# A change to a kernel

A Trainium2 kernel in raw Bass. Each change is traced through the code before it is run; then its result is given, and at the end why.

## The inputs

The reference program's inputs, by name, type and shape:

~~~text
L0_attn_x: float32 [16, 512, 128]
L0_attn_Wq: float32 [128, 128]
L0_attn_bq: float32 [128]
L0_attn_Wk: float32 [128, 128]
L0_attn_bk: float32 [128]
L0_attn_Wv: float32 [128, 128]
L0_attn_bv: float32 [128]
L0_attn_Wo: float32 [128, 128]
L0_attn_bo: float32 [128]
L0_ffn_shared_up: float32 [2, 64, 128]
L0_ffn_shared_down: float32 [2, 128, 64]
L0_ffn_routed_up: float32 [16, 64, 128]
L0_ffn_routed_down: float32 [16, 128, 64]
L0_ffn_router_w: float32 [16, 128]
L1_attn_qw: float16 [128, 128]
L1_attn_kw: float16 [128, 128]
L1_attn_vw: float16 [128, 128]
L1_attn_ow: float16 [128, 128]
L1_ffn_router_w: float32 [128, 8]
L1_ffn_router_b: float32 [8]
L1_ffn_w1: float32 [8, 128, 1024]
L1_ffn_w2: float32 [8, 512, 128]
~~~

## The kernel

This version passes the check below. Parts that the changes do not touch are left out, as marked.

~~~python
from contextlib import ExitStack
import numpy as np
import concourse.bass as bass
from concourse import mybir
ALU = mybir.AluOpType
ACT = mybir.ActivationFunctionType
F32 = mybir.dt.float32
F16 = mybir.dt.float16
BF16 = mybir.dt.bfloat16
I32 = mybir.dt.int32
U32 = mybir.dt.uint32
AX_X = mybir.AxisListType.X
P = 128
B, L, D = 16, 512, 128
NT = L // P
H, HD = 16, 8
G = H // 4
MROW = 4 * HD
HP = H // 2
NR0, TOPK, ED = 16, 4, 64
NC = 1 + NR0 * ED // P
KVW = 2 * D + 1 + NR0
E1, F1 = 8, 512
FC = F1 // P
CAP = B * L + P
NTILE = B * NT + E1
RING = 4
SL = 5
U = 4
NTAB = NTILE + U
# ... lines 31 to 35 left out
SCALE = float(np.sqrt(np.float16(D)))
K_ID, K_NEG, K_BD, K_TRI, K_ONE, K_SINB, K_COSB, K_RC, K_RS, K_SC, K_BH, K_T, K_E, K_J, K_EYE = range(15)
WIDTHS = [P, 4 * P, P, P, P, L, L, L, L, 2 * NT, H, NT, 3 * E1 + 1, NTAB, P // 2]
KO = np.concatenate([[0], np.cumsum(WIDTHS)]).astype(int)
def constants():
    f = np.float32
    t = np.zeros((P, int(KO[-1])), f)
# ... lines 43 to 53 left out
    put(K_T, i[:, None] + P * np.arange(NT)[None, :])
# ... lines 55 to 65 left out
    put(K_E, np.concatenate([np.arange(E1) * CAP, E1 - np.arange(E1), np.arange(E1 + 1)])[None, :].astype(f))
# ... lines 67 to 72 left out
SLOTS = [[(0, 0, 0, 0), (1, 1, 0, 0)], [(0, 2, 0, 0), (1, 3, 0, 0)],
# ... lines 74 to 77 left out
NS = SL * G
VALUES = {1: (0, 1), 3: (2, 3), 4: (4,)}
def valued(n):
    return 3 * (n // SL) + (1, 1, 2, 2, 3)[n % SL]
BEGIN = {"gated": 1}
VALUED = [u for u in range(NS) if u % SL in VALUES]
def placed(**places):
    return [(at, name, VALUED[k] if name == "value" else k + BEGIN.get(name, 0)) for name, ats in places.items()
            for k, at in enumerate(ats)]
FIRST = placed(
# ... lines 88 to 97 left out
    gT=[-40.05],
    at0T=[-39.05])
SECOND = placed(
    down=[-34.9, -33.5, -33.2, -30.9, -30.85, -30.2, -29.3, -28.65, -27.8],
    gated=[-36.55, -35, -34.1, -33.5, -33.05, -32.45, -29.9, -28.6],
    x1=[-27.4],
# ... lines 104 to 107 left out
    parts=[-23.55, -22.35],
    relay=[-20],
# ... lines 110 to 113 left out
    ranks=[-17.05],
    sort=[-18.25, -17.5, -14.95, -13.45])
ATTENTION = placed(
    score=[0, 0.1, 1.45, 3.05, 7.4, 8.2, 9.25, 10.3, 12.35, 13.05, 13.85, 14.05, 14.6, 14.7, 15.2, 15.35, 15.75,
           16.1, 16.95, 19.25],
    max=[-7.8, -7.8, -7.75, -3.6, -2.85, -2.05, 0.4, 0.75, 1.2, 1.35, 3.45, 4.1, 4.85, 4.9, 5.25, 5.9, 7.1, 8.3, 9.3,
         10.35],
    mparts=[-2.85, 3.3, 8.15, 10.35],
    mrows=[-0.85, 5.2, 10.4, 12.1],
    value=[1.45, 7.5, 9.7, 12.65, 13.95, 14.35, 14.95, 15.65, 17, 19.2, 20.15, 20.2],
    sums=[14.4, 20.45],
# ... lines 125 to 130 stand in the diff
def tile(n):
    return TILE0 + STEP * n
LAST += [(tile(n) + 0.05, "load", n + U) for n in range(NTILE)]
LAST += [(tile(n - 1) - 0.5, "staged", n) for n in range(NTILE)] + [(tile(n - 1) + 0.3, "rows", n) for n in range(NTILE)]
LAST += [(tile(n - 1) - 0.15, "turned", n) for n in range(NTILE)] + [(tile(n), "hidden", n) for n in range(NTILE)]
LAST += [(tile(n + 1) + 0.15, "outputs", n) for n in range(NTILE)]
NBETWEEN = sum(tile(n) < max(at for at, *_ in ATTENTION) + 2 * STEP for n in range(NTILE))
# ... lines 138 to 143 stand in the diff
    "gT": ("gT", 1), "at0T": ("at0T", 1), "x1": ("x1", 1), "xnT1": ("xl", 1), "logits": ("logits", 1),
    "rope": ("rope", 2), "v": ("vst", 1), "heads": ("heads", 2), "ranks": ("base", 1), "mrows": ("mrow", G), "mT": ("mT", 1), "out": ("x2", 1),
}
TWO = ("attn0", "rope")
def banks(order):
    turns, free, held = [5, 6, 7], [None] * 8, None
    work, snext = {}, 0
    def take():
        at = turns.pop(0)
        if at == held:
            turns.append(at)
            at = turns.pop(0)
        turns.append(at)
        return at
    for stage in order:
        name, b, i = stage
        if name in ("max", "score"):
            work[stage] = [(snext, free[snext])]
            free[snext] = ("max", b * G * NU + i + 1) if name == "max" else ("exp", b * NS + i + 1)
# ... lines 163 to 166 left out
        if name == "down" and i == 0:
            held = take()
            work[stage] = [(held, free[held])]
        if name == "down" and i == NC - 1:
            free[held], held = ("yT", b + 1), None
        if name in FREED:
            sem, per = FREED[name]
            work[stage] = []
            for _ in range(2 if name in TWO else 1):
                at = take()
                work[stage].append((at, free[at]))
                free[at] = sem, b * per + i + 1
        if name == "turned":
            if i == 0:
                turns = [7]
            at = take() if i < NBETWEEN else 2
            work[stage] = [(at, free[at])]
            free[at] = "xsT", i + 1
        if name == "hidden":
            at = 5 if i < NBETWEEN or i % 2 else 0
            work[stage] = [(at, free[at])]
            free[at] = free[at + 1] = "glu", i + 1
        if name == "outputs":
            at = take() if i < NBETWEEN else 3 + i % 2
            work[stage] = [(at, free[at])]
            free[at] = "ycopy", i + 1
    return work
def once(names):
    return names.split()
SEMS = once(
    "xnT0_mm kvr_mm up_mm q_mm kv_mm attn0_mm gT_mm at0T_mm downs y_mm xnT1_mm logits_mm qk_mm v_mm ranks_mm "
# ... lines 198 to 207 stand in the diff
    m = Memory()
    def sb(name, shape, dt=F32, where=ctx):
        return where.enter_context(nc.sbuf_tensor(name, shape, dt))
    m.X = sb("X", [P, B * NT, D])
# ... lines 212 to 225 stand in the diff
    m.negb = sb("negb", [P, 2, 2, P], BF16)
    m.nm = sb("nm", [P, 2, NT, 4])
    m.mt = sb("mt", [P, 2, NT, 2, P], F16)
    m.nms = sb("nms", [P, NT, 2, 2])
    m.oT = sb("oT", [P, L])
    m.rsum = sb("rsum", [P, NT, 8])
# ... lines 232 to 235 left out
    m.share = early[:, NC * L:]
    m.w1 = early[:, 0:E1 * 2 * F1]
    m.kvr = m.share[:, 0:NT * KVW].rearrange("p (t c) -> p t c", t=NT)
    m.ks = m.share[:, NT * KVW:NT * KVW + 2 * L].rearrange("p (t s d) -> p t s d", t=NT, s=2)
    m.qs = m.share[:, NT * KVW + 2 * L:NT * KVW + 4 * L].rearrange("p (s l) -> p s l", s=2)
    m.gates = m.share.rearrange("p (c l) -> p c l", c=NC - 1)
    with ExitStack() as side:
# ... lines 243 to 252 left out
        m.rw1 = sb("rw1", [P, E1], where=side)
        m.rb1 = sb("rb1", [P, E1], where=side)
        m.trib = sb("trib", [P, P], BF16, side)
        m.oneb = sb("oneb", [P, P], BF16, side)
        m.neghalf = sb("neghalf", [P, NT], where=side)
        m.st = sb("st", [P, 2, NT, 6], where=side)
# ... lines 259 to 265 stand in the diff
        m.kvm = sb("kvm", [P, 2, D + H], where=side)
        m.den = sb("den", [P, NT, H], where=side)
        m.rden = sb("rden", [P, NT, H], where=side)
        m.parts = sb("parts", [P, 2, L], F16, side)
        m.at0 = sb("at0", [P, NT, H, HD], where=side)
        m.at0T = sb("at0T", [P, L], where=side)
# ... lines 272 to 278 left out
        m.gT = m.yT[0:NR0, :]
        m.xh, m.xl = m.parts[:, 0, :], m.parts[:, 1, :]
# ... lines 281 to 285 left out
        m.e1 = sb("e1", [P, NT, E1], where=side)
        m.p1 = sb("p1", [P, NT, E1], where=side)
        m.oh = sb("oh", [P, NT, E1], where=side)
        m.ohb = sb("ohb", [P, NT, E1], BF16, side)
        m.rk = sb("rk", [P, NT, E1], where=side)
        m.slotu = sb("slotu", [P, NT], U32, side)
# ... lines 292 to 303 stand in the diff
    m.ja, m.jb = both[:, 0], both[:, 1]
    m.tanh = sb("tanh", [P, 2, F1])
    m.act1 = sb("act1", [P, 2, F1])
    m.ysb = sb("ysb", [P, U, D])
# ... lines 308 to 324 stand in the diff
    def bank(stage, n=0):
        i, freed = work[stage][n]
        if freed:
            pe.wait_ge(s[freed[0]], freed[1])
        return m.PS[:, i, :]
    def turn(ps, src, done):
        for t in range(NT):
            ins = pe.transpose(ps[:, t * P:(t + 1) * P], src(t), ident)
        ins.then_inc(s[done], 1)
    def xnT0(b, i):
        pe.wait_ge(s["norm0"], b + 1)
        turn(bank(("xnT0", b, i)), lambda t: m.xn[0][:, t, :], "xnT0_mm")
# ... lines 337 to 339 left out
        ps = bank(("kvr", b, t))
# ... lines 341 to 344 left out
        ps = bank(("up", b, c))
# ... lines 346 to 348 left out
        ps = bank(("q", b, i))
# ... lines 350 to 352 left out
        ps = bank(("kv", b, i))
# ... lines 354 to 358 left out
    def attn0(b, i):
        pe.wait_ge(s["kv"], b + 1)
        pe.wait_ge(s["qs"], b + 1)
        got = [bank(("attn0", b, i), n) for n in range(2)]
        for t in range(NT):
            for sc in range(2):
                ins = pe.matmul(got[t // 2][:, t % 2 * 256:t % 2 * 256 + D + H], m.qs[:, sc, t * P:(t + 1) * P],
                                m.kvm[:, sc, :], start=(sc == 0), stop=(sc == 1))
        ins.then_inc(s["attn0_mm"], 1)
    def gT(b, i):
        pe.wait_ge(s["gate"], b + 1)
        ps = bank(("gT", b, i))
# ... lines 371 to 376 left out
    def down(b, c):
# ... lines 378 to 381 left out
        else:
            pe.wait_ge(s["gated"], b * (NC - 1) + c)
# ... lines 384 to 386 left out
    def x1(b, i):
        pe.wait_ge(s["yT"], b + 1)
        turn(bank(("x1", b, i)), lambda t: m.yT[:, t * P:(t + 1) * P], "y_mm")
    def xnT1(b, i):
        pe.wait_ge(s["norm1"], b + 1)
        turn(bank(("xnT1", b, i)), lambda t: m.xn[1][:, t, 0:D], "xnT1_mm")
    def logits(b, i):
        pe.wait_ge(s["xh"], b + 1)
        ps = bank(("logits", b, i))
# ... lines 396 to 406 left out
        ps = bank(("v", b, i))
# ... lines 408 to 412 left out
    def ranks(b, i):
        pe.wait_ge(s["onehot"], b + 1)
        ps = bank(("ranks", b, i))
# ... lines 416 to 422 left out
    def score_banks(stage):
        i, freed = work[stage][0]
# ... lines 425 to 427 left out
    def head(tensor, b, h, columns):
        at = 64 * (h % 2)
        return tensor[b % 2][at:at + MROW + 2, h // 2, columns]
    def masks(ps, places, side, done):
        for half in range(2):
            for k in range(2):
                first, last = places[k][0] // P, places[k][-1] // P
                o = ps[:, k, :].rearrange("p (a c) -> p a c", c=P)[:, first:last + 1:max(last - first, 1), 64 * half:64 * half + 64]
                rows = slice(64 * k, 64 * k + 64)
                ins = pe.matmul(o, m.negb[rows, side, half, :],
                                m.eyeb[rows, :].unsqueeze(1).to_broadcast([64, len(places[k]), 64]),
                                start=False, stop=(half == 1), skip_group_check=True)
        ins.then_inc(s[done], 1)
    def maxima(b, i):
        g, n = divmod(i, NU)
        if i == 0:
            pe.wait_ge(s["d_relayed"], 16 * 10 * (b + 1))
        ps = score_banks(("max", b, i))
# ... lines 446 to 449 left out
        masks(ps, [[o + qt * P for bank, _, qt, o in MAXIMA[n] if bank == k] for k in range(2)], 1, "max_mm")
    def mrows(b, g):
        pe.wait_ge(s["mparts"], b * G + g + 1)
        ps = bank(("mrows", b, g)).bitcast(F16)
# ... lines 454 to 461 left out
        ps = score_banks(("score", b, u))
# ... lines 463 to 467 left out
    def value(b, u):
        g = u // SL
        pe.wait_ge(s["kept"], b * NS + u + 1)
# ... lines 471 to 475 left out
        parts = [(n, *part) for n in VALUES[u % SL] for part in SLOTS[n]]
        for n, k, j, kt, o in sorted(parts, key=lambda part: part[3]):
            r = (b * NS + g * SL + n) % RING
# ... lines 479 to 482 left out
    def heads(b, i):
        pe.wait_ge(s["oT"], 2 * b + i + 1)
        turn(bank(("heads", b, i)), lambda t: m.oT[:, t * P:(t + 1) * P], "oT_mm")
    def mT(b, i):
        pe.wait_ge(s["heads"], 2 * (b + 1))
# ... lines 488 to 490 left out
        ps = bank(("out", b, i))
# ... lines 492 to 494 left out
    def turned(_, n):
        pe.wait_ge(s[f"d_xs{n % U}"], 16 * (n // U + 1))
        ps = bank(("turned", 0, n))
        pe.transpose(ps[:, 0:P], m.xsb[:, n % U, 0:D], ident).then_inc(s["xsT_mm"], 1)
    def hidden(_, n):
        pe.wait_ge(s["staged"], n + 1)
        pe.wait_ge(s["xsT"], n + 1)
        bank(("hidden", 0, n))
        at = work[("hidden", 0, n)][0][0]
        for i in range(2 * FC):
            ins = pe.matmul(m.PS[:, at + i // FC, i % FC * P:(i % FC + 1) * P], m.w1s[:, n % WS, i * P:(i + 1) * P],
                            m.xsT[:, n % 2, :], start=True, stop=True)
        ins.then_inc(s["h_mm"], 1)
    def outputs(_, n):
        if n == 0:
            pe.wait_ge(s["d_w2"], 16)
        off = pe.value_load(m.ji[0:1, 1, n:n + 1], min_val=0, max_val=(E1 - 1) * FC * D)
        pe.wait_ge(s["glu"], n + 1)
        ps = bank(("outputs", 0, n))
        for c in range(FC):
            ins = pe.matmul(ps[:, 0:D], m.act1[:, n % 2, c * P:(c + 1) * P], m.w2[:, bass.ds(off + c * D, D)],
                            start=(c == 0), stop=(c == FC - 1))
        ins.then_inc(s["yo_mm"], 1)
    share = dict(xnT0=xnT0, kvr=kvr, up=up, q=q, kv=kv, attn0=attn0, gT=gT, at0T=at0T, down=down, x1=x1, xnT1=xnT1,
                 logits=logits, rope=rope, v=v, ranks=ranks, max=maxima, mrows=mrows, score=scores, value=value,
                 heads=heads, mT=mT, out=out, turned=turned, hidden=hidden, outputs=outputs)
    pe.wait_ge(s["d_w"], 16 * NW)
    pe.wait_ge(s["casts"], 1)
    for name, b, i in order:
        if name in share:
            share[name](b, i)
def scalar_program(nc, m, s, order, work):
    act = nc.scalar
    def wk(stage, n=0):
        return m.PS[:, work[stage][n][0], :]
    def xnT0(b, i):
        act.wait_ge(s["xnT0_mm"], b + 1)
        act.copy(m.xnT[0][:, :], wk(("xnT0", b, i))).then_inc(s["xnT0"], 1)
    def up(b, c):
# ... lines 534 to 536 left out
        act.activation(m.hid[:, c, :], wk(("up", b, c)), ACT.Gelu).then_inc(s["up"], 1)
    def q(b, i):
        act.wait_ge(s["q_mm"], b + 1)
        if b:
            act.wait_ge(s["qs"], b)
        act.activation(m.qT[:, :], wk(("q", b, i)), ACT.Relu, bias=m.cols[:, 0:1]).then_inc(s["q"], 1)
# ... lines 543 to 545 left out
    def gT(b, i):
# ... lines 547 to 549 left out
        act.copy(m.gT, wk(("gT", b, i))[0:NR0, :]).then_inc(s["gT"], 1)
    def at0T(b, i):
        act.wait_ge(s["at0T_mm"], b + 1)
        act.copy(m.at0T[:, :], wk(("at0T", b, i))).then_inc(s["at0T"], 1)
    def down(b, c):
        if c == NC - 1:
            act.wait_ge(s["downs"], b + 1)
            act.wait_ge(s["d_gate"], 16 * (b + 1))
            act.activation(m.yT[:, :], wk(("down", b, 0)), ACT.Identity, bias=m.cols[:, 1:2]).then_inc(s["yT"], 1)
    def xnT1(b, i):
        act.wait_ge(s["xnT1_mm"], b + 1)
        ps = wk(("xnT1", b, i))
        act.copy(m.xh, ps)
        act.copy(m.xnT[1][:, :], ps).then_inc(s["xh"], 1)
    def parts(b, n):
        act.wait_ge(s["rotated"], 2 * b + n + 1)
        if b:
            act.wait_ge(s["d_relay" + "qk"[n]], 16 * (2 + n) * b)
        act.copy(m.qkh[:, n, :], m.ra[:, :]).then_inc(s["high"], 1)
    def v(b, i):
# ... lines 570 to 572 left out
        for half in range(2):
            src = wk(("v", b, i)).rearrange("p (t h d) -> p t h d", d=32, t=NT)[:, :, half::2, :]
            to = m.vst[b % 2][:, :, :, 16 * half:16 * half + HD].rearrange("p t (g j) d -> p t g j d", j=4)
            ins = act.copy(to[:, :, half::2, :, :], src.rearrange("p t g (j d) -> p t g j d", d=HD))
# ... lines 577 to 580 left out
    def mrows(b, g):
        act.wait_ge(s["m_mm"], b * G + g + 1)
        ps = wk(("mrows", b, g)).bitcast(F16).rearrange("p (x l) -> p x l", x=2)
        for k in range(2):
            at = 64 * k + MROW
            ins = act.copy(m.qp[b % 2][at:at + 2, 2 * g:2 * g + 2, :], ps[at:at + 2, :, :])
        ins.then_inc(s["mrow"], 1)
    def scores(b, u):
        n = b * NS + u
# ... lines 590 to 595 left out
    def sums(b, i):
# ... lines 597 to 599 left out
        act.copy(m.oT[:, :], m.PS[:, m.PV, :]).then_inc(s["oT"], 1)
    def mT(b, i):
        act.wait_ge(s["mT_mm"], b + 1)
        act.copy(m.mT[:, :], wk(("mT", b, i))).then_inc(s["mT"], 1)
    def staged(_, n):
        if n == 0:
            act.wait_ge(s["tables"], 1)
            act.wait_ge(s["d_w1"], 16)
# ... lines 608 to 610 left out
        act.copy(m.w1s[:, n % WS, :], m.w1[:, bass.ds(off, 2 * F1)]).then_inc(s["staged"], 1)
    def turned(_, n):
        act.wait_ge(s["xsT_mm"], n + 1)
        if n >= 2:
            act.wait_ge(s["h_mm"], n - 1)
        act.copy(m.xsT[:, n % 2, :], wk(("turned", 0, n))[:, 0:P]).then_inc(s["xsT"], 1)
    def hidden(_, n):
        act.wait_ge(s["h_mm"], n + 1)
# ... lines 619 to 631 stand in the diff
    act.copy(m.negb[:, :, :, :], const(m, K_NEG).rearrange("p (s h c) -> p s h c", s=2, h=2))
    act.copy(m.trib[:, :], const(m, K_TRI))
    act.copy(m.oneb[:, :], const(m, K_ONE))
    act.copy(m.wo1[:, :], m.o16[:, :]).then_inc(s["casts"], 1)
    act.wait_ge(s["fills"], 3)
    for name, b, i in order:
        if name in share:
            share[name](b, i)
def vector_program(nc, m, s, order, work):
    dve = nc.vector
    chain = [0]
    def wk(stage, n=0):
        return m.PS[:, work[stage][n][0], :]
    def alone():
        dve.sem_inc(s["junk"], 1)
    def then(ins):
        chain[0] += 1
        ins.then_inc(s["chain"], 1)
        dve.wait_ge(s["chain"], chain[0])
    def stats(n, b):
        xt = m.X[:, b * NT:(b + 1) * NT, :]
        alone()
        for t in range(NT):
            ins = dve.bn_stats(m.st[:, n, t, :], xt[:, t, :])
        then(ins)
        alone()
# ... lines 658 to 660 left out
    def normalize(n, b):
        xt = m.X[:, b * NT:(b + 1) * NT, :]
        dve.wait_ge(s[f"rstd{n}"], b + 1)
        for t in range(NT):
            ins = dve.tensor_scalar(m.xn[n][:, t, 0:D], xt[:, t, :], m.mv[:, n, t, 0:1], m.rstd[:, n, t:t + 1],
                                    ALU.subtract, ALU.mult)
        ins.then_inc(s[f"norm{n}"], 1)
    def stats0(b, i):
        if b == 1:
            dve.wait_ge(s["d_restx"], 16)
# ... lines 671 to 675 left out
    def norm1(b, i):
        if b:
            dve.wait_ge(s["xnT1_mm"], b)
            dve.wait_ge(s["d_sorted"], 16 * NT * b)
        normalize(1, b)
    def kvr(b, t):
        dve.wait_ge(s["kvr_mm"], b * NT + t + 1)
        if t == 0 and b:
            dve.wait_ge(s["gated"], (NC - 1) * b)
        dve.tensor_tensor(m.kvr[:, t, :], wk(("kvr", b, t))[:, 0:KVW], m.bkv[:, :], ALU.add).then_inc(s["kvr"], 1)
        dve.wait_ge(s["kvr"], b * NT + t + 1)
        for sc in range(2):
            ins = dve.tensor_scalar(m.ks[:, t, sc, :], m.kvr[:, t, 0:D], 0.0,
                                    const(m, K_SC)[:, sc * NT + t:sc * NT + t + 1], ALU.max, ALU.mult)
        ins.then_inc(s["ks"], 1)
    def kv(b, i):
        dve.wait_ge(s["kv_mm"], b + 1)
        ps = wk(("kv", b, i))
        if b:
            dve.wait_ge(s["attn0_mm"], b)
        for sc in range(2):
            dve.tensor_tensor(m.kvm[:, sc, 0:D], ps[:, sc * 256:sc * 256 + D], const(m, K_BD), ALU.mult)
            ins = dve.tensor_scalar(m.kvm[:, sc, D:], const(m, K_BH), ps[:, sc * 256 + D:sc * 256 + D + 1], None, ALU.mult)
        ins.then_inc(s["kv"], 1)
    def shifted(src, width, ex, done):
        then(dve.tensor_reduce(m.sm[:, 0, :], src, AX_X, ALU.max))
        dve.tensor_tensor(ex, src, m.sm[:, 0, :].unsqueeze(2).to_broadcast([P, NT, width]),
                          ALU.subtract).then_inc(s[done], 1)
    def shares(ex, width, out):
        then(dve.tensor_reduce(m.sm[:, 1, :], ex, AX_X, ALU.add))
        then(dve.reciprocal(m.sm[:, 2, :], m.sm[:, 1, :]))
        return dve.tensor_tensor(out, ex, m.sm[:, 2, :].unsqueeze(2).to_broadcast([P, NT, width]), ALU.mult)
# ... lines 708 to 710 left out
    def gate(b, i):
        dve.wait_ge(s["e0"], b + 1)
        then(shares(m.e0[:, :, :], NR0, m.px[:, :, 0:NR0]))
        alone()
# ... lines 715 to 718 left out
        alone()
# ... lines 720 to 725 left out
    def attn0(b, i):
        got = [wk(("attn0", b, i), n) for n in range(2)]
# ... lines 728 to 735 left out
        for n in range(2):
            o = got[n].rearrange("p (t c) -> p t c", t=2)[:, :, 0:D].rearrange("p t (h d) -> p t h d", h=H)
            r = m.rden[:, 2 * n:2 * n + 2, :].unsqueeze(3).to_broadcast([P, 2, H, HD])
            ins = dve.tensor_tensor(m.at0[:, 2 * n:2 * n + 2, :, :], o, r, ALU.mult)
        ins.then_inc(s["at0"], 1)
    def x1(b, i):
        xt = m.X[:, b * NT:(b + 1) * NT, :]
        dve.wait_ge(s["y_mm"], b + 1)
        dve.tensor_tensor(xt, xt, wk(("x1", b, i)).rearrange("p (t d) -> p t d", t=NT), ALU.add).then_inc(s["x1"], 1)
    def stats1(b, i):
        dve.wait_ge(s["x1"], b + 1)
        stats(1, b)
    def xnT1(b, i):
        dve.wait_ge(s["xh"], b + 1)
        dve.tensor_tensor(m.xl, wk(("xnT1", b, i)), m.xh, ALU.subtract).then_inc(s["xl"], 1)
    def logits(b, i):
        dve.wait_ge(s["logits_mm"], b + 1)
        dve.tensor_tensor(m.lg1[:, :, :], wk(("logits", b, i))[:, 0:NT * E1].rearrange("p (t e) -> p t e", t=NT),
                          m.rb1[:, :].unsqueeze(1).to_broadcast([P, NT, E1]), ALU.add).then_inc(s["logits"], 1)
    def rope(b, n):
# ... lines 756 to 758 left out
        dve.tensor_tensor(m.ra[:, :], wk(("rope", b, n), 0), const(m, K_RC), ALU.mult)
        dve.wait_ge(s["qk_mm"], 2 * (2 * b + n) + 2)
        dve.tensor_tensor(m.rb[:, :], wk(("rope", b, n), 1), const(m, K_RS), ALU.mult).then_inc(s["rope"], 1)
    def parts(b, n):
        dve.wait_ge(s["high"], 2 * b + n + 1)
        if b:
            dve.wait_ge(s["d_relay" + "qk"[n]], 16 * (2 + n) * b)
        dve.tensor_tensor(m.qkl[:, n, :], m.ra[:, :], m.qkh[:, n, :], ALU.subtract).then_inc(s["low"], 1)
    def route1(b, i):
        dve.wait_ge(s["logits"], b + 1)
# ... lines 769 to 777 stand in the diff
        then(dve.tensor_tensor(m.rk[:, :, :], m.rk[:, :, :], desc, ALU.mult))
        then(dve.tensor_reduce(m.s1[:, 4, :], m.rk[:, :, :], AX_X, ALU.max))
        if b:
            dve.wait_ge(s["ranks_mm"], b)
        first = m.s1[:, 4, :].unsqueeze(2).to_broadcast([P, NT, E1])
        dve.tensor_tensor(m.ohb[:, :, :], first, desc, ALU.is_equal)
        dve.tensor_tensor(m.oh[:, :, :], first, desc, ALU.is_equal).then_inc(s["onehot"], 1)
    def ranks(b, i):
        ps = wk(("ranks", b, i))
        dve.wait_ge(s["ranks_mm"], b + 1)
        dve.wait_ge(s["onehot"], b + 1)
        then(dve.tensor_tensor(m.rk[:, :, :], ps[:, 0:NT * E1].rearrange("p (t e) -> p t e", t=NT),
                               m.base[:, :].unsqueeze(1).to_broadcast([P, NT, E1]), ALU.add))
        dve.tensor_tensor(m.base[:, :], m.base[:, :], ps[:, NT * E1:(NT + 1) * E1], ALU.add).then_inc(s["base"], 1)
        then(dve.tensor_tensor(m.rk[:, :, :], m.rk[:, :, :], m.oh[:, :, :], ALU.mult))
        dve.tensor_scalar(m.token[:, :], m.token[:, :], float(L), None, ALU.add)
        then(dve.tensor_reduce(m.s1[:, 2, :], m.rk[:, :, :], AX_X, ALU.add))
        if b:
            dve.wait_ge(s["d_sorted"], 16 * NT * b)
        dve.tensor_copy(m.xn[1][:, :, D], m.token[:, :])
        dve.tensor_copy(m.slotu[:, :], m.s1[:, 2, :]).then_inc(s["slots"], 1)
    def maxima(b, i):
        g, n = divmod(i, NU)
        bank = work[("max", b, i)][0][0]
        ps = m.PS[:, bank:bank + 2, :]
        nm = m.nm[:, g % 2, :, :]
        dve.wait_ge(s["max_mm"], b * G * NU + i + 1)
        if n < 2:
            dve.tensor_reduce(nm[:, 3, 2 * n:2 * n + 2], ps, AX_X, ALU.max, negate=True).then_inc(s["max"], 1)
        elif n < 4:
            dve.tensor_reduce(nm[:, 2, 2 * n - 4:2 * n - 2], ps[:, :, 0:3 * P], AX_X, ALU.max, negate=True)
            dve.tensor_reduce(nm[:, 0, 2 * n - 4:2 * n - 2], ps[:, :, 3 * P:], AX_X, ALU.max,
                              negate=True).then_inc(s["max"], 1)
        else:
            dve.tensor_reduce(nm[:, 1, :].rearrange("p (c k) -> p k c", k=2),
                              ps.rearrange("p k (c q) -> p k c q", c=2), AX_X, ALU.max,
                              negate=True).then_inc(s["max"], 1)
    def mparts(b, g):
# ... lines 816 to 821 left out
        dve.tensor_scalar(mt[:, :, :, :, MROW], nm, 1.0 / BIG, None, ALU.mult)
        then(dve.tensor_scalar(m.nms[:, :, :, :], nm, 1.0 / BIG, None, ALU.mult))
        dve.tensor_tensor(mt[:, :, :, :, MROW + 1], m.nms[:, :, :, :], mt[:, :, :, :, MROW],
                          ALU.subtract).then_inc(s["mparts"], 1)
    def heads(b, i):
        o = wk(("heads", b, i)).rearrange("p (t h c) -> p t h c", t=NT, h=8)
        dve.wait_ge(s["oT_mm"], 2 * b + i + 1)
        if b or i:
            dve.wait_ge(s["heads"], 2 * b + i)
        then(dve.reciprocal(m.rsum[:, :, :], o[:, :, :, HD]))
        if i == 0 and b:
            dve.wait_ge(s["mT_mm"], b)
        r = m.rsum[:, :, :].unsqueeze(3).to_broadcast([P, NT, 8, HD])
# ... lines 835 to 842 stand in the diff
        ti, tf, ja, jb, jr, ji = m.ti, m.tf, m.ja, m.jb, m.jr, m.ji
        jj = const(m, K_J).unsqueeze(1).to_broadcast([P, E1 + 1, NTAB])
        def over_j(v):
            return v.unsqueeze(2).to_broadcast([P, E1 + 1, NTAB])
        if k == 0:
            dve.wait_ge(s["vst"], B)
            dve.wait_ge(s["d_sorted"], 16 * NT * B)
            dve.tensor_copy(ti[:, 0, 0:E1], m.base[:, :]).then_inc(s["rowzero"], 1)
            then(dve.tensor_tensor(tf[:, 0, 0:E1], m.base[:, :], E, ALU.subtract))
            then(dve.tensor_scalar(tf[:, 0, 0:E1], tf[:, 0, 0:E1], float(P - 1), None, ALU.add))
# ... lines 853 to 856 left out
        elif k == 1:
            for e in range(E1):
                then(dve.tensor_tensor(tf[:, 2, e + 1:e + 2], tf[:, 2, e:e + 1], tf[:, 1, e:e + 1], ALU.add))
            then(dve.memset(tf[:, 3, :], 1e9))
            then(dve.tensor_copy(tf[:, 3, 0:E1], tf[:, 2, 1:E1 + 1]))
        elif k == 2:
            then(dve.tensor_tensor(ja, jj, over_j(tf[:, 2, :]), ALU.is_ge))
            then(dve.tensor_tensor(jb, jj, over_j(tf[:, 3, :]), ALU.is_lt))
            then(dve.tensor_tensor(ja, ja, jb, ALU.mult))
        elif k == 3:
            then(dve.tensor_tensor(jb, ja, over_j(idx9), ALU.mult))
            then(dve.tensor_reduce(jr[:, 0, :], jb.rearrange("p e j -> p j e"), AX_X, ALU.add))
        elif k == 4:
            then(dve.tensor_tensor(jb, ja, over_j(tf[:, 2, :]), ALU.mult))
            then(dve.tensor_reduce(jr[:, 1, :], jb.rearrange("p e j -> p j e"), AX_X, ALU.add))
        else:
            then(dve.tensor_tensor(jr[:, 1, :], const(m, K_J), jr[:, 1, :], ALU.subtract))
            then(dve.tensor_scalar(jr[:, 1, :], jr[:, 1, :], float(P), None, ALU.mult))
            then(dve.scalar_tensor_tensor(out=jr[:, 2, :], in0=jr[:, 0, :], scalar=float(CAP), in1=jr[:, 1, :],
                                          op0=ALU.mult, op1=ALU.add))
            then(dve.tensor_scalar(jr[:, 3, :], jr[:, 2, :], float(E1 * CAP), None, ALU.min))
            then(dve.tensor_scalar(jr[:, 0, :], jr[:, 0, :], float(E1 - 1), float(2 * F1), ALU.min, ALU.mult))
            then(dve.tensor_copy(ji[:, 0, :], jr[:, 0, :]))
            then(dve.tensor_scalar(ji[:, 1, :], ji[:, 0, :], 1, None, ALU.arith_shift_right))
            dve.tensor_copy(ji[:, 2, :], jr[:, 3, :]).then_inc(s["tables"], 1)
    def hidden(_, n):
        at = work[("hidden", 0, n)][0][0]
        dve.wait_ge(s["tanh"], n + 1)
        if n >= 2:
            dve.wait_ge(s["yo_mm"], n - 1)
        dve.scalar_tensor_tensor(out=m.tanh[:, n % 2, :], in0=m.tanh[:, n % 2, :], scalar=1.0, in1=m.PS[:, at, :],
                                 op0=ALU.add, op1=ALU.mult).then_inc(s["silu"], 1)
# ... lines 889 to 897 stand in the diff
    for name, b, i in order:
        if name in share:
            share[name](b, i)
            if not started:
                started = True
# ... lines 903 to 914 stand in the diff
        pool.sem_inc(s["junk"], 1)
    def stats(n, b):
        pool.wait_ge(s[f"mean{n}"], b + 1)
        pool.tensor_scalar(m.ve[:, n, :], m.mv[:, n, :, 1], EPS, None, ALU.add).then_inc(s[f"var{n}"], 1)
        pool.wait_ge(s[f"var{n}"], b + 1)
        pool.tensor_tensor(m.rstd[:, n, :], m.ve[:, n, :], m.neghalf[:, :], ALU.pow).then_inc(s[f"rstd{n}"], 1)
# ... lines 921 to 924 left out
    def q(b, i):
        pool.wait_ge(s["q"], b + 1)
        pool.tensor_tensor(m.qs[:, 0, :], m.qT[:, :], const(m, K_SINB), ALU.mult)
        pool.tensor_tensor(m.qs[:, 1, :], m.qT[:, :], const(m, K_COSB), ALU.mult).then_inc(s["qs"], 1)
    def gated(b, c):
        if c == 1:
            pool.wait_ge(s["d_gates"], 32 * (b + 1))
        pool.wait_ge(s["up"], b * NC + c + 1)
        pool.tensor_tensor(m.hid[:, c, :], m.hid[:, c, :], m.gates[:, c - 1, :], ALU.mult).then_inc(s["gated"], 1)
    def scores(b, u):
        n = b * NS + u
        pool.wait_ge(s["exp"], n + 1)
        at = [o for bank, _, _, o in SLOTS[u % SL] if bank == 0]
        tiles = m.pt[:, n % RING, :].rearrange("p (t c) -> p t c", c=P)
        if at[-1] == 3 * P:
            diagonal = [tiles[:, o // P::NT, :] for o in at]
        else:
            diagonal = [tiles[:, ::NT // len(at), :]]
        for part in diagonal:
            ins = pool.affine_select(part, part, [[0, part.shape[1]], [1, P]], ALU.is_ge, nothing, base=0, channel_multiplier=-1)
        ins.then_inc(s["kept"], 1)
    def rope(b, n):
        pool.wait_ge(s["rope"], 2 * b + n + 1)
        pool.tensor_tensor(m.ra[:, :], m.ra[:, :], m.rb[:, :], ALU.add).then_inc(s["rotated"], 1)
    def sort(b, t):
        if t == 0:
            pool.wait_ge(s["slots"], b + 1)
            alone()
        pool.indirect_dma_start(m.xs_d, bass.IndirectOffsetOnAxis(ap=m.slotu[:, t:t + 1], axis=0),
                                m.xn[1][:, t, :], None).then_inc(s["d_sorted"], 16)
    def spares(_, i):
# ... lines 956 to 993 stand in the diff
        pool.memset(m.vst[i][:, :, :, :], 0.0).then_inc(s["fills"], 1)
    pool.wait_ge(s["fills"], 2)
    for i in range(2):
        for half in range(2):
            ones = m.vst[i][:, :, :, 16 * half + HD:16 * half + HD + 1].rearrange("p t (g j) d -> p t g j d", j=4)
            for t in range(NT):
                ins = pool.memset(ones[:, t, half::2, :, :], 1.0)
    ins.then_inc(s["fills"], 1)
    pool.wait_ge(s["fills"], 3)
    for i in range(2):
        for k in range(2):
            pool.memset(m.kp[i][64 * k + MROW:64 * k + MROW + 2, :, :], BIG).then_inc(s["ones"], 1)
            pool.wait_ge(s["ones"], 2 * i + k + 1)
    pool.wait_ge(s["d_w"], 16 * NW)
# ... lines 1008 to 1013 stand in the diff
        sp.wait_ge(s["gT"], b + 1)
        if b:
            sp.wait_ge(s["d_gates"], 32 * b)
        sp.dma_start(m.gate_d, m.gT).then_inc(s["d_gate"], 16)
        sp.wait_ge(s["d_gate"], 16 * (b + 1))
        sp.wait_ge(s["attn0_mm"], b + 1)
        sp.wait_ge(s["gate"], b + 1)
        for i in range(2):
            src = m.gate_d.rearrange("(c i) l -> i c l", i=2)[i].unsqueeze(0).to_broadcast([ED, NC - 1, L])
            sp.dma_start(m.gates[i * ED:(i + 1) * ED, :, :], src).then_inc(s["d_gates"], 16)
    def parts(b, n):
        sp.wait_ge(s["low"], 2 * b + n + 1)
        if b:
            sp.wait_ge(s["d_relayed"], 16 * 10 * b)
        for c, src in enumerate((m.qkh, m.qkl, m.qkh)[:2 + n]):
            sp.dma_start(m.relay[n][:, c, :, :], src[:, n, :]).then_inc(s["d_relay" + "qk"[n]], 16)
    def relayed(b, i):
        if b >= 2:
            sp.wait_ge(s["score_mm"], NS * (b - 1))
        else:
            sp.wait_ge(s["fills"], 1)
        nothing = m.zeros[0:2, 0:D].bitcast(F16).unsqueeze(1).to_broadcast([2, HP * L // (2 * D), 2 * D])
        for k in range(2):
            at = 64 * k + MROW
            rows = m.qp[b % 2][at:at + 2, :, :].rearrange("r h l -> r (h l)").rearrange("r (a c) -> r a c", c=2 * D)
            sp.dma_start(rows, nothing).then_inc(s["d_relayed"], 16)
        for n in range(2):
            sp.wait_ge(s["d_relay" + "qk"[n]], 16 * (2 + n) * (b + 1))
            for half in range(2):
                for k in range(2):
                    first = half if n else 0
                    src = m.relay[n][k::2, first:first + 2, :, :].rearrange("h c d l -> (c d) h l")
                    at = 64 * k + 2 * HD * half
                    sp.dma_start((m.qp, m.kp)[n][b % 2][at:at + 2 * HD, :, :], src).then_inc(s["d_relayed"], 16)
    def w1(_, i):
        sp.wait_ge(s["downs"], B)
        sp.wait_ge(s["gated"], (NC - 1) * B)
        sp.dma_start(m.w1, io["w1"]).then_inc(s["d_w1"], 16)
    def w2(_, i):
        sp.wait_ge(s["v_mm"], B)
        sp.wait_ge(s["vst"], B)
        sp.wait_ge(s["ranks_mm"], B)
        sp.wait_ge(s["slots"], B)
        sp.wait_ge(s["d_sorted"], 16 * NT * B)
        sp.dma_start(m.w2[:, :], io["w2"]).then_inc(s["d_w2"], 16)
    def pads(_, i):
        sp.wait_ge(s["rowzero"], 1)
        for e in range(E1):
            row = sp.value_load(m.ti[0:1, 0, e:e + 1], min_val=0, max_val=E1 * CAP - P)
            sp.dma_start(m.xs_d[bass.ds(row, P), :], m.zeros[:, :]).then_inc(s["d_pad"], 16)
        sp.dma_start(m.xs_d[E1 * CAP:E1 * CAP + P, :], m.zeros[:, :]).then_inc(s["d_pad"], 16)
    def load(_, n):
        u = n % U
        if n == 0:
            sp.wait_ge(s["d_pad"], 16 * (E1 + 1))
            sp.wait_ge(s["tables"], 1)
# ... lines 1070 to 1078 stand in the diff
        sp.dma_start(to[:, :], io[name]).then_inc(s["d_w"], 16)
    sp.dma_start(m.down[:, :, :], io["down"]).then_inc(s["d_w"], 16)
    sp.dma_start(m.X[:, NT:, :], m.x_d[:, 1:].rearrange("p b t d -> p (b t) d")).then_inc(s["d_restx"], 16)
    sp.wait_ge(s["ones"], 4)
# ... lines 1083 to 1099 stand in the diff
    with ExitStack() as ctx:
        s = {n: ctx.enter_context(nc.semaphore("s_" + n)) for n in SEMS + ["junk"]}
        m = place(nc, ctx, io)
        sync_program(nc, m, s, io, order)
        pool_program(nc, m, s, order, work)
        vector_program(nc, m, s, order, work)
        scalar_program(nc, m, s, order, work)
        tensor_program(nc, m, s, order, work)
_INS = [("x", (B, L, D), "float32"), ("consts", (P, int(KO[-1])), "float32"), ("wkv", (P, KVW), "float32"),
# ... lines 1109 to 1112 left out
        ("w1", (P, E1 * 2 * F1), "float32"), ("w2", (P, E1 * FC * D), "float32")]
def build(nc):
    io = {n: nc.dram_tensor("in_" + n, list(s), mybir.dt.from_np(np.dtype(d)), kind="ExternalInput").ap()
          for n, s, d in _INS}
    io["out"] = nc.dram_tensor("out_y", [B, L, D], F32, kind="ExternalOutput").ap()
    program(nc, io)
def layouts(a):
# ... lines 1120 to 1125 left out
    rows = lambda v: np.broadcast_to(v[None, :], (P, v.size))
    by_place = lambda w: w.reshape(2, 2, 4, HD, D).transpose(0, 2, 1, 3, 4).reshape(D, D)
    return {
        "x": a["L0_attn_x"], "consts": constants(),
        "wkv": np.concatenate([a["L0_attn_Wk"].T, a["L0_attn_Wv"].T, np.zeros((D, 1), f), a["L0_ffn_router_w"].T], 1),
        "bkv": rows(np.concatenate([a["L0_attn_bk"], a["L0_attn_bv"], np.ones(1, f), np.zeros(NR0, f)])),
# ... lines 1132 to 1134 left out
        "v16": a["L1_attn_vw"], "o16": by_place(a["L1_attn_ow"]), "rw1": a["L1_ffn_router_w"], "rb1": rows(a["L1_ffn_router_b"]),
        "w1": a["L1_ffn_w1"].transpose(1, 0, 2).reshape(P, -1),
        "w2": a["L1_ffn_w2"].reshape(E1, FC, P, D).transpose(2, 0, 1, 3).reshape(P, -1),
# ... lines 1138 to 1146 left out
~~~

## The check

Each version is built for the chip and then run in the instruction-level simulator with its race detector on. The run must end, and the outputs must be finite and agree with the reference within bounds. A version can fail by a data race, a semaphore race, a deadlock, NaN or inf, wrong values, a read of memory that it has not written, or a refusal by the build. The simulator fills memory that was never written with NaN and refuses most reads of bytes that still belong to an earlier tile.

## Change 1, to the kernel above

~~~diff
--- before.py
+++ after.py
@@ -125,6 +125,9 @@
     heads=[14.85, 21.25],
     mT=[22.85],
     out=[24.55])
+KEEP = [(max(at for at, name, _ in SECOND if name == "x1") + 0.5, "keep", 0),
+        (max(at for at, name, _ in ATTENTION if name == "out") + 0.5, "keep", 1)]
+ATTENTION += KEEP
 LAST = [(-19.5, "w1", 0), (-4.5, "w2", 0), (-13, "spares", 0)] + [(-12.4 + 1.2 * k, "tables", k) for k in range(6)]
 LAST += [(-11, "pads", 0)] + [(-5, "load", n) for n in range(U)]
 TILE0, STEP = 0, 1.3
@@ -138,6 +141,7 @@
 def stages():
     out = [(NS * b + at, name, b, i) for b in range(B) for at, name, i in FIRST + SECOND + ATTENTION]
     out += [(NS * (B - 1) + at, name, 0, i) for at, name, i in LAST]
+    out = [stage for stage in out if stage[1] != "keep" or (stage[2] >= B - LATE) == (stage[3] == 0)]
     return [tuple(stage) for _, *stage in sorted(out, key=lambda stage: stage[0])]
 FREED = {
     "xnT0": ("xnT0", 1), "kvr": ("kvr", NT), "up": ("up", NC), "q": ("q", 1), "kv": ("kv", 1), "attn0": ("at0", 1),
@@ -198,10 +202,10 @@
     "m_mm max_mm score_mm pv oT_mm mT_mm out_mm xsT_mm h_mm yo_mm "
     "casts xnT0 up q gT at0T e0 yT xh high vst e1 mrow exp oT mT xsT staged tanh ycopy "
     "mean0 mean1 norm0 norm1 kvr ks kv px gate at0 x1 xl logits rope low onehot base slots mparts sub0 sub1 "
-    "max heads x2 tables rowzero silu glu chain final "
-    "fills kept ones var0 var1 rstd0 rstd1 qs gated rotated noaT spare nextspare rows xsorted spare_rows "
-    "d_x d_w d_restx d_gate d_gates d_relayq d_relayk d_relayed d_sorted d_w1 d_w2 d_pad d_out"
-) + [f"d_xs{u}" for u in range(U)] + [f"d_ys{u}" for u in range(U)] + ["d_y"]
+    "max heads x2 tables rowzero silu glu chain "
+    "fills kept ones var0 var1 rstd0 rstd1 qs gated rotated noaT spare rows zero "
+    "d_x d_w d_restx d_gate d_gates d_relayq d_relayk d_relayed d_sorted d_w1 d_w2 d_pad d_x1 d_x2 d_out"
+) + [f"d_{kind}{u}" for kind in ("xs", "xg", "ys") for u in range(U)]
 class Memory:
     pass
 def place(nc, ctx, io):
@@ -212,14 +216,12 @@
     m.kc = sb("kc", [P, int(KO[-1])])
     m.base = sb("base", [P, E1])
     m.token = sb("token", [P, NT])
-    m.pmax = sb("pmax", [P, B * NT])
-    m.zeros = sb("zeros", [P, D + 1])
+    m.zeros = sb("zeros", [P, D + 2])
     m.qp = [sb(f"qp{i}", [P, HP, L], F16) for i in range(2)]
     m.kp = [sb(f"kp{i}", [P, HP, L], F16) for i in range(2)]
     flow = sb("flow", [P, 2 * NT * H * VW + RING * 2 * L])
     m.vst = [flow[:, i * NT * H * VW:(i + 1) * NT * H * VW].rearrange("p (t h c) -> p t h c", t=NT, h=H) for i in range(2)]
     m.pt = flow[:, 2 * NT * H * VW:].rearrange("p (r c) -> p r c", r=RING)
-    m.yg = flow[:, :].rearrange("p (t d) -> p t d", d=D)
     m.wo1 = sb("wo1", [P, D])
     m.eyeb = sb("eyeb", [P, P // 2], BF16)
     m.identh = sb("identh", [P, P], F16)
@@ -259,7 +261,7 @@
         m.mv = sb("mv", [P, 2, NT, 2], where=side)
         m.ve = sb("ve", [P, 2, NT], where=side)
         m.rstd = sb("rstd", [P, 2, NT], where=side)
-        m.xn = [sb(f"xn{n}", [P, NT, D + n], where=side) for n in range(2)]
+        m.xn = [sb(f"xn{n}", [P, NT, D + 2 * n], where=side) for n in range(2)]
         m.xnT = [sb(f"xnT{n}", [P, L], where=side) for n in range(2)]
         m.ra = sb("ra", [P, L], where=side)
         m.qT = sb("qT", [P, L], where=side)
@@ -292,12 +294,11 @@
     m.w2 = sb("w2", [P, E1 * FC * D])
     m.ti = sb("ti", [P, 4, E1 + 1], I32)
     m.tf = sb("tf", [P, 6, E1 + 1])
-    m.spare = sb("spare", [P, 1])
-    m.isno = sb("isno", [P, 1])
     m.rowu = sb("rowu", [P, U], U32)
     m.jr = sb("jr", [P, 4, NTAB])
     m.ji = sb("ji", [P, 3, NTAB], I32)
-    m.xsb = sb("xsb", [P, U, D + 1])
+    m.xsb = sb("xsb", [P, U, D + 2])
+    m.x2g = sb("x2g", [P, U, D])
     m.xsT = sb("xsT", [P, 2, P])
     m.w1s = sb("w1s", [P, WS, 2 * F1])
     both = m.w1s[:, :, :].rearrange("p w f -> p (w f)")[:, 0:2 * (E1 + 1) * NTAB].rearrange("p (k e j) -> p k e j", k=2, j=NTAB)
@@ -308,17 +309,20 @@
     m.PS = ctx.enter_context(nc.psum_tensor("PS", [P, 8, L], F32))
     m.relay = [nc.dram_tensor("relay_" + n, [H, k, HD, L], F16, kind="Internal").ap() for n, k in (("q", 2), ("k", 3))]
     m.gate_d = nc.dram_tensor("gate_rows", [NR0, L], F32, kind="Internal").ap()
-    m.xs_d = nc.dram_tensor("xs", [(E1 + 1) * CAP, D + 1], F32, kind="Internal").ap()
-    m.ys_d = nc.dram_tensor("ys", [B * L + (U + NTILE + 2) * P, D], F32, kind="Internal").ap()
+    m.xs_d = nc.dram_tensor("xs", [(E1 + 1) * CAP, D + 2], F32, kind="Internal").ap()
+    m.x2_d = nc.dram_tensor("x2", [B * L, D], F32, kind="Internal").ap()
     m.x_d = io["x"].rearrange("b (t p) d -> p b t d", p=P)
+    m.x2_b = m.x2_d.rearrange("(b t p) d -> p b t d", t=NT, p=P)
     m.out_d = io["out"].rearrange("b (t p) d -> p b t d", p=P)
+    m.out_r = io["out"].rearrange("b l d -> (b l) d")
     m.PV = 4
     return m
 def const(m, i):
     return m.kc[:, int(KO[i]):int(KO[i + 1])]
 WS = 3
 NW = 13
-Q = 4
+LATE = 2
+NOROW = 2 * B * L
 def tensor_program(nc, m, s, order, work):
     pe = nc.tensor
     ident = const(m, K_ID)
@@ -619,13 +623,9 @@
         if n >= 2:
             act.wait_ge(s["silu"], n - 1)
         act.activation(m.tanh[:, n % 2, :], wk(("hidden", 0, n)), ACT.Tanh, scale=0.5).then_inc(s["tanh"], 1)
-    def outputs(_, n):
-        act.wait_ge(s["yo_mm"], n + 1)
-        act.wait_ge(s[f"d_ys{n % U}"], 16 * (n // U + 1))
-        act.copy(m.ysb[:, n % U, :], wk(("outputs", 0, n))[:, 0:D]).then_inc(s["ycopy"], 1)
     share = dict(xnT0=xnT0, up=up, q=q, route0=route0, gT=gT, at0T=at0T, down=down, xnT1=xnT1, parts=parts,
                  v=v, route1=route1, mrows=mrows, score=scores, sums=sums, mT=mT, staged=staged, turned=turned,
-                 hidden=hidden, outputs=outputs)
+                 hidden=hidden)
     act.wait_ge(s["d_w"], 16 * NW)
     act.copy(m.eyeb[:, :], const(m, K_EYE))
     act.copy(m.identh[:, :], const(m, K_ID))
@@ -769,9 +769,11 @@
         shifted(m.lg1[:, :, :], E1, m.e1[:, :, :], "sub1")
     def expert(b, i):
         dve.wait_ge(s["e1"], b + 1)
+        if b:
+            dve.wait_ge(s["d_sorted"], 16 * NT * b)
         then(shares(m.e1[:, :, :], E1, m.p1[:, :, :]))
         dve.tensor_reduce(m.s1[:, 3, :], m.p1[:, :, :], AX_X, ALU.max)
-        then(dve.tensor_reduce(m.pmax[:, b * NT:(b + 1) * NT], m.p1[:, :, :], AX_X, ALU.max))
+        then(dve.tensor_reduce(m.xn[1][:, :, D + 1], m.p1[:, :, :], AX_X, ALU.max))
         desc = m.kc[:, int(KO[K_E]) + E1:int(KO[K_E]) + 2 * E1].unsqueeze(1).to_broadcast([P, NT, E1])
         then(dve.tensor_tensor(m.rk[:, :, :], m.p1[:, :, :], m.s1[:, 3, :].unsqueeze(2).to_broadcast([P, NT, E1]),
                                ALU.is_equal))
@@ -835,8 +837,13 @@
         dve.tensor_tensor(m.merged[:, :, i, :, :], o[:, :, :, 0:HD], r, ALU.mult).then_inc(s["heads"], 1)
     def out(b, i):
         xt = m.X[:, b * NT:(b + 1) * NT, :]
+        ps = wk(("out", b, i)).rearrange("p (t d) -> p t d", t=NT)
         dve.wait_ge(s["out_mm"], b + 1)
-        dve.tensor_tensor(xt, xt, wk(("out", b, i)).rearrange("p (t d) -> p t d", t=NT), ALU.add).then_inc(s["x2"], 1)
+        if b < B - LATE:
+            dve.tensor_tensor(xt, xt, ps, ALU.add).then_inc(s["x2"], 1)
+        else:
+            dve.wait_ge(s["d_x1"], 16 * (b - (B - LATE) + 1))
+            dve.tensor_copy(xt, ps).then_inc(s["x2"], 1)
     def tables(_, k):
         E = m.kc[:, int(KO[K_E]):int(KO[K_E]) + E1]
         idx9 = m.kc[:, int(KO[K_E]) + 2 * E1:int(KO[K_E + 1])]
@@ -889,9 +896,18 @@
         dve.wait_ge(s["silu"], n + 1)
         dve.scalar_tensor_tensor(out=m.act1[:, n % 2, :], in0=m.tanh[:, n % 2, :], scalar=0.5, in1=m.PS[:, at + 1, :],
                                  op0=ALU.mult, op1=ALU.mult).then_inc(s["glu"], 1)
+    def outputs(_, n):
+        u = n % U
+        dve.wait_ge(s["yo_mm"], n + 1)
+        dve.wait_ge(s[f"d_xg{u}"], 16 * (n // U + 1))
+        if n >= U:
+            dve.wait_ge(s[f"d_ys{u}"], 16 * (n // U))
+        dve.scalar_tensor_tensor(out=m.ysb[:, u, :], in0=wk(("outputs", 0, n))[:, 0:D], scalar=m.xsb[:, u, D + 1:D + 2],
+                                 in1=m.x2g[:, u, :], op0=ALU.mult, op1=ALU.add).then_inc(s["ycopy"], 1)
     share = dict(stats0=stats0, norm0=norm0, norm1=norm1, kvr=kvr, kv=kv, route0=route0, gate=gate, attn0=attn0, x1=x1,
                  stats1=stats1, xnT1=xnT1, logits=logits, rope=rope, parts=parts, route1=route1, expert=expert,
-                 ranks=ranks, max=maxima, mparts=mparts, heads=heads, out=out, tables=tables, hidden=hidden)
+                 ranks=ranks, max=maxima, mparts=mparts, heads=heads, out=out, tables=tables, hidden=hidden,
+                 outputs=outputs)
     dve.wait_ge(s["d_x"], 16)
     dve.wait_ge(s["fills"], 3)
     started = False
@@ -903,12 +919,6 @@
                 dve.wait_ge(s["d_w"], 16 * NW)
                 dve.tensor_scalar(m.token[:, :], const(m, K_T), -float(L), None, ALU.add)
                 then(dve.tensor_copy(m.base[:, :], m.kc[:, int(KO[K_E]):int(KO[K_E]) + E1]))
-    n = B * NT // Q
-    for q in range(Q):
-        y, xq = m.yg[:, q * n:(q + 1) * n, :], m.X[:, q * n:(q + 1) * n, :]
-        dve.wait_ge(s[f"d_xs{q}"], 16 * (NTILE // U + 2))
-        then(dve.tensor_tensor(y, y, m.pmax[:, q * n:(q + 1) * n].unsqueeze(2).to_broadcast([P, n, D]), ALU.mult))
-        dve.tensor_tensor(xq, xq, y, ALU.add).then_inc(s["final"], 1)
 def pool_program(nc, m, s, order, work):
     pool = nc.gpsimd
     def alone():
@@ -956,38 +966,37 @@
         pool.wait_ge(s["v_mm"], B)
         pool.wait_ge(s["ranks_mm"], B)
         pool.wait_ge(s["d_relayk"], 48 * B)
-        pool.tensor_scalar(m.spare[:, :], const(m, K_T)[:, 0:1], float(B * L + U * P + 1), None, ALU.add).then_inc(s["spare"], 1)
-        pool.tensor_scalar(m.rowu[:, :], const(m, K_T), float(B * L), None, ALU.add).then_inc(s["spare_rows"], 1)
-        pool.wait_ge(s["spare_rows"], 1)
-        pool.wait_ge(s["spare"], 1)
-        alone()
-        for u in range(U):
-            pool.indirect_dma_start(m.ys_d, bass.IndirectOffsetOnAxis(ap=m.rowu[:, u:u + 1], axis=0),
-                                    m.zeros[:, 0:D], None).then_inc(s[f"d_ys{u}"], 16)
+        pool.memset(m.x2g[:, :, :], 0.0).then_inc(s["spare"], 1)
     def rows(_, n):
         u = n % U
+        if n == 0:
+            pool.wait_ge(s["spare"], 1)
+            pool.wait_ge(s["d_x2"], 16 * (B - LATE))
+            pool.wait_ge(s["d_x1"], 16 * LATE)
         pool.wait_ge(s[f"d_xs{u}"], 16 * (n // U + 1))
-        pool.wait_ge(s[f"d_ys{u}"], 16 * (n // U + 1))
-        if n:
-            pool.wait_ge(s["nextspare"], n)
-        pool.tensor_scalar(m.isno[:, :], m.xsb[:, u, D:D + 1], 0.0, m.spare[:, 0:1], ALU.is_lt,
-                           ALU.mult).then_inc(s["spare"], 1)
-        pool.wait_ge(s["spare"], n + 2)
-        pool.tensor_scalar(m.rowu[:, u:u + 1], m.isno[:, :], m.xsb[:, u, D:D + 1], None, ALU.add).then_inc(s["rows"], 1)
-        pool.tensor_scalar(m.spare[:, :], m.spare[:, :], float(P), None, ALU.add).then_inc(s["nextspare"], 1)
+        if n >= U:
+            pool.wait_ge(s[f"d_ys{u}"], 16 * (n // U))
+        pool.tensor_copy(m.rowu[:, u:u + 1], m.xsb[:, u, D:D + 1]).then_inc(s["rows"], 1)
+        if n >= U:
+            pool.wait_ge(s["ycopy"], n - U + 1)
+        pool.wait_ge(s["rows"], n + 1)
+        alone()
+        pool.indirect_dma_start(m.x2g[:, u, :], None, m.x2_d, bass.IndirectOffsetOnAxis(ap=m.rowu[:, u:u + 1], axis=0),
+                                bounds_check=B * L - 1, oob_is_err=False).then_inc(s[f"d_xg{u}"], 16)
     def outputs(_, n):
         u = n % U
         pool.wait_ge(s["ycopy"], n + 1)
         pool.wait_ge(s["rows"], n + 1)
         alone()
-        pool.indirect_dma_start(m.ys_d, bass.IndirectOffsetOnAxis(ap=m.rowu[:, u:u + 1], axis=0),
-                                m.ysb[:, u, :], None).then_inc(s[f"d_ys{u}"], 16)
+        pool.indirect_dma_start(m.out_r, bass.IndirectOffsetOnAxis(ap=m.rowu[:, u:u + 1], axis=0), m.ysb[:, u, :], None,
+                                bounds_check=B * L - 1, oob_is_err=False).then_inc(s[f"d_ys{u}"], 16)
     share = dict(stats0=stats0, stats1=stats1, q=q, gated=gated, score=scores, rope=rope, sort=sort, spares=spares, rows=rows,
                  outputs=outputs)
     nothing = pool.to_reg(0.0)
     pool.memset(m.neghalf[:, :], -0.5)
-    pool.memset(m.zeros[:, 0:D], 0.0)
-    pool.memset(m.zeros[:, D:], -1.0)
+    pool.memset(m.zeros[:, :], 0.0).then_inc(s["zero"], 1)
+    pool.wait_ge(s["zero"], 1)
+    pool.memset(m.zeros[:, D:D + 1], float(NOROW))
     pool.memset(m.px[:, :, NR0:], -1.0)
     pool.memset(m.mt[:, :, :, :, :], 0.0)
     for i in range(2):
@@ -1008,6 +1017,12 @@
     for name, b, i in order:
         if name in share:
             share[name](b, i)
+    pool.wait_ge(s["x2"], B)
+    for u in range(U):
+        pool.wait_ge(s[f"d_ys{u}"], 16 * (NTILE // U))
+    for b in range(B - LATE, B):
+        pool.dma_start(m.out_d[:, b], m.X[:, b * NT:(b + 1) * NT, :], accum_op=ALU.add).then_inc(s["d_out"], 16)
+    pool.wait_ge(s["d_out"], 16 * LATE)
 def sync_program(nc, m, s, io, order):
     sp = nc.sync
     def gT(b, i):
@@ -1070,9 +1085,17 @@
         if n >= U:
             sp.wait_ge(s["xsT_mm"], n - U + 1)
             sp.wait_ge(s["rows"], n - U + 1)
+            sp.wait_ge(s["ycopy"], n - U + 1)
         row = sp.value_load(m.ji[0:1, 2, n:n + 1], min_val=0, max_val=E1 * CAP)
         sp.dma_start(m.xsb[:, u, :], m.xs_d[bass.ds(row, P), :]).then_inc(s[f"d_xs{u}"], 16)
-    share = dict(gT=gT, parts=parts, relay=relayed, w1=w1, w2=w2, pads=pads, load=load)
+    def keep(b, late):
+        src = m.X[:, b * NT:(b + 1) * NT, :]
+        if late:
+            sp.wait_ge(s["x2"], b + 1)
+        else:
+            sp.wait_ge(s["x1"], b + 1)
+        sp.dma_start(m.x2_b[:, b], src).then_inc(s["d_x2" if late else "d_x1"], 16)
+    share = dict(gT=gT, parts=parts, relay=relayed, keep=keep, w1=w1, w2=w2, pads=pads, load=load)
     sp.dma_start(m.X[:, 0:NT, :], m.x_d[:, 0]).then_inc(s["d_x"], 16)
     for to, name in ((m.kc, "consts"), (m.wkv, "wkv"), (m.bkv, "bkv"), (m.wq, "wq"), (m.wo, "wo"), (m.cols, "cols"),
                      (m.up, "up"), (m.qk16, "qk16"), (m.v16, "v16"), (m.o16, "o16"), (m.rw1, "rw1"), (m.rb1, "rb1")):
@@ -1083,17 +1106,6 @@
     for name, b, i in order:
         if name in share:
             share[name](b, i)
-    n = B * NT // Q
-    for u in range(U):
-        sp.wait_ge(s[f"d_ys{u}"], 16 * (NTILE // U + 1))
-    for q in range(Q):
-        src = m.ys_d[q * n * P:(q + 1) * n * P, :].rearrange("(t p) d -> p t d", p=P)
-        sp.dma_start(m.yg[:, q * n:(q + 1) * n, :], src).then_inc(s[f"d_xs{q}"], 16)
-    for q in range(Q):
-        sp.wait_ge(s["final"], q + 1)
-        sp.dma_start(m.out_d[:, q * B // Q:(q + 1) * B // Q].rearrange("p b t d -> p (b t) d"),
-                     m.X[:, q * n:(q + 1) * n, :]).then_inc(s["d_out"], 16)
-    sp.wait_ge(s["d_out"], 16 * Q)
 def program(nc, io):
     order = stages()
     work = banks(order)
~~~

### Trace

1. Hunks in order.
- Stages: `KEEP` adds "keep" entries, i=0 half a step after x1 and i=1 half a step after out. `ATTENTION += KEEP` also raises the maximum that `NBETWEEN` reads.
- `stages()` keeps i=0 for b>=14 and i=1 for b<14.
- `SEMS`: drops final, nextspare, xsorted, spare_rows, d_y; adds zero, d_x1, d_x2, d_xg0..3.
- SBUF: `zeros`, `xn[1]`, `xsb` grow to D+2; `pmax`, `yg`, `spare`, `isno` go; `x2g` [P,4,128] comes.
- DRAM: `xs_d` rows become D+2, `ys_d` goes, `x2_d` [8192,128] and the view `out_r` come.
- Scalar loses outputs. Vector gains outputs, a `d_sorted` wait in expert, the max share written to `xn[1][:, :, D+1]`, and a late branch in out. The final vector loop goes.
- Pool: spares becomes a memset; rows copies the index and gathers; outputs scatters to `out_r`; the tail adds two accumulating DMAs.
- Sync: load waits on ycopy, keep is new, and the final block goes.

2. Bank plan. `tile(n)=1.3n`. The limit was 24.55+2.6=27.15, giving NBETWEEN 21. It is now 25.05+2.6=27.65, giving 22. Only n=21 changes: hidden 21 is odd and uses bank 5 either way, while turned 21 and outputs 21 now use bank 7. Turned 21 is preceded in bank 7 by outputs 18, so `bank` waits for ycopy 19. Outputs 19 then waits for xsT 22. Both are produced by earlier stages, and no cycle forms.

3. ycopy producer. It moves from scalar to vector, and `free[at] = "ycopy", i + 1` still names the engine that reads the bank. Vector outputs waits for `yo_mm` n+1 before its PSUM read. One PSUM tensor input, the SBUF `x2g` and a [P,1] SBUF scalar are legal on VectorE.

4. Pads and unused rows. `zeros[:, D:D+1]` is NOROW=16384, written after the "zero" wait, with column D+1 zero. Sorted rows carry the token in D and the share in D+1. 16384 is above 8191 and `oob_is_err=False` skips it. Could a skipped row of `x2g` be NaN? `pool.memset(m.x2g[:, :, :], 0.0)` precedes, and rows(0) waits spare>=1. Closed.

5. `xn[1]` column D+1. Is it rewritten while batch b-1's sort still reads it? The new line `dve.wait_ge(s["d_sorted"], 16 * NT * b)` covers that. Sort of b waits `slots`, which vector increments after the share is written and waited on.

6. Slot reuse, n=4, u=0. Load 4 waits xsT_mm 1, rows 1, ycopy 1, so `xsb[:,0]` has had its last reader. Rows 4 waits d_xs0 32 and d_ys0 16 before rewriting `rowu`; since d_ys0 follows the ycopy that waited d_xg0, both the gather and the scatter are done with it. The gather into `x2g[:,0]` waits ycopy 1. Vector outputs 4 waits d_ys0 16 before `ysb[:,0]`. Last trip n=71: d_xs3 288, d_ys3 272. The pool tail waits 16*18=288 per slot. All these waits are for the whole sum outstanding on their semaphore.

7. Placement of `x2g`. It lies over old side buffers, and spares waits only for v_mm, ranks_mm and d_relayk. The sizes on the omitted lines decide which buffer lies beneath, so this stays open.

8. keep and d_x2. For b=0..13, `sp.wait_ge(s["x2"], b + 1)`, then the store. The only reader waits `16 * (B - LATE)` = 224, the total of fourteen stores. Several may be in flight, but only the full sum is waited for. Sound.

9. keep and d_x1. keep(14) stands at 280-26.9=253.1 and keep(15) at 273.1; each waits only x1 (15, then 16) before `sp.dma_start(m.x2_b[:, b], src)` increments d_x1. Nothing on sync waits for d_x1 between them. Is keep(14) known complete before keep(15) issues? x1(15) on vector waits y_mm, and the printed lines of sync, vector, pool and tensor wait on d_x1 only in out (b>=14) and rows(0), both later.

10. The waits. out(14) stands at 304.55 and does `dve.wait_ge(s["d_x1"], 16 * (b - (B - LATE) + 1))`, i.e. >=16, then `dve.tensor_copy(xt, ps)` over X of batch 14. By vector's own order x1(15), at 272.6, has already run, so keep(15) is free to have issued. Two DMAs are then outstanding on one semaphore whose total is 32. Does the shared sync queue settle it? The Trainium skill's DMA page states that completion is not FIFO per issuing engine, and that a semaphore wait can pass on a later DMA's early engine completions when two in-flight DMAs share it. So 8 increments of keep(14) and 8 of keep(15) meet the wait for 16, and the copy may overwrite X rows that keep(14) still reads.

11. Does the rest of the code ever rely on such a partial sum? d_relayed: parts(b+1) waits 160*(b+1) before relayed(b+1) adds more. d_gate and d_gates wait within gT before the next batch's DMAs. d_sorted: the sorts of b+1 need `slots`, which needs d_sorted of b. d_w and d_pad are waited at their totals. d_x1 is the one threshold below what can be outstanding. out(15) waits 32, and rows(0) waits 32; both are totals.

12. Arithmetic of the late branch. `x2_d` holds x1, the scatter writes x1 + p*y, and the tail adds the attention output held in X. The tail waits x2 16 and all d_ys, so the accumulating DMAs follow every scatter. The two accumulations touch different batches. GpSimd issues them, as accumulation requires. The sum is right.

13. Deadlock. rows(0), at 299, needs keep(13), at 285.05, and both x1 stores, all earlier. Load m waits ycopy m-3, whose outputs stage comes later in the list, but sync has no later work that vector, pool or tensor need for it. No cycle.

14. Weighing. The finding is the d_x1 wait for 16 at out(14), which keep(14) and keep(15) can meet together. It is structural and present on every schedule in which keep(15) was issued, which vector's order permits well before. The possible overwrite of X is its consequence and needs unlucky timing. The open placement of `x2g` ranks behind. The forecast is a semaphore race; the doubt is whether two DMAs on one queue are treated as ordered.

Verdict before the run: it fails with a semaphore race (chance of passing: 31 in 100).

### Result

The version failed with a semaphore race.

~~~text
SemaphoreRace: The program ends on core 0 but no engine of the core is ordered after these semaphore increments. Wait for each on core 0 before the program ends (a plain Pool drain also waits for Pool's own DMAs):
  semaphore $203 s_d_xs0: SP (I-1927) (incremented it to 304)
  semaphore $204 s_d_xs1: SP (I-1944) (incremented it to 304)
  semaphore $205 s_d_xs2: SP (I-1961) (incremented it to 304)
  semaphore $206 s_d_xs3: SP (I-1978) (incremented it to 304)
~~~

## Trying a fix

The message names the last increments of d_xs0 to d_xs3, to 304, all from SP. Loads run to n=75: 76 loads, 19 per slot, 19*16 = 304. The last waits, in `rows` for n=68 to 71, ask for 288, so loads 72 to 75 go unawaited. The change deleted vector's closing wait for `16 * (NTILE // U + 2)` = 320, which covered them. Step 6 stopped at 288. A repair needs a wait for 304 or no surplus loads; nothing uses those tiles, so the loads are dropped. A separate fault stands at step 10: out(14) waits d_x1 for 16, and keep(15)'s increments are ordered neither after that wait nor after keep(14)'s. Waiting for `16 * LATE` counts both stores.

~~~diff
--- before.py
+++ after.py
@@ -134,5 +134,5 @@
 def tile(n):
     return TILE0 + STEP * n
-LAST += [(tile(n) + 0.05, "load", n + U) for n in range(NTILE)]
+LAST += [(tile(n) + 0.05, "load", n + U) for n in range(NTILE - U)]
 LAST += [(tile(n - 1) - 0.5, "staged", n) for n in range(NTILE)] + [(tile(n - 1) + 0.3, "rows", n) for n in range(NTILE)]
 LAST += [(tile(n - 1) - 0.15, "turned", n) for n in range(NTILE)] + [(tile(n), "hidden", n) for n in range(NTILE)]
@@ -843,5 +843,5 @@
             dve.tensor_tensor(xt, xt, ps, ALU.add).then_inc(s["x2"], 1)
         else:
-            dve.wait_ge(s["d_x1"], 16 * (b - (B - LATE) + 1))
+            dve.wait_ge(s["d_x1"], 16 * LATE)
             dve.tensor_copy(xt, ps).then_inc(s["x2"], 1)
     def tables(_, k):
~~~

Each slot now has 18 loads, ending at 288, which `rows` waits for; `turned`, `rows` and `outputs` still find tiles 0 to 71. The stronger d_x1 wait cannot deadlock: keep(15) needs only x1(15), which vector runs before out(14). Space and bank plan are unchanged. Wrong values remain possible. A pass is still favoured. Chance of passing: 73 in 100.

The patched version passed the check.

The pass confirms that ending the loads at n=71 answers the message. Those transfers are gone, so that fault is cured, not hidden, and nothing useful is lost. The separate fault claimed at step 10 is not one, and the d_x1 hunk adds no order. `rows(0)` on Pool waits for d_x1 at 32 before it issues its gather. Vector's `outputs(0)`, at 301.45, waits for that gather's d_xg0, and it stands before out(14) at 304.55, so both stores have ended by then with either threshold. No run tested that hunk alone. "Needs only x1(15)" omits sync's earlier queued work, which also comes before out(14). The patched version was not run on a chip.

## Why change 1 failed

The rule comes from the message: some engine must be ordered after every DMA's increment before the program ends, even where nothing reads the data. Before the change the surplus loads were covered by accident: sync's final block put one more DMA on each slot's semaphore, and vector waited for the total because it needed that block's data. Whether a DMA still in flight at program end harms a chip was not run.

The trace in hindsight. The forecast of a semaphore race was right, but for another semaphore: the message does not list d_x1. Step 6 says "Last trip n=71: d_xs3 288", which is the last trip of `rows`, not of `load`. Step 1 notes that the final blocks go, yet no step lists the wait that went with them. Step 14's "The finding is the d_x1 wait" is not the fault reported.

Steps 10, 11 and 14 are wrong about d_x1. The Trainium skill's DMA page does say that two in-flight DMAs sharing a semaphore can meet a partial wait together, but neither store is still in flight when out(14) waits. Step 9 had named the wait in `rows(0)`; step 10 did not follow it through the gather and d_xg0 to vector's `outputs(0)`. So nothing is outstanding on d_x1 at the wait for 16, and the copy cannot overwrite rows that keep(14) still reads. Step 7 rests on left-out lines; the patched version's run raised no objection there.

To carry over. When a change removes a kernel's closing waits, compare each DMA semaphore's final total, counting surplus prefetch trips, with the highest wait that remains; for Pool's own DMAs, by the message, a plain Pool drain also serves.
